# A change to a kernel

A Trainium2 kernel in Tile. Each change is traced through the code before it is run; then its result is given, and at the end why.

## The inputs

From the reference program:

~~~python
kernel_name = 'mk_conv_attn_hybrid_d4_conv_nchw256_0988f4'
~~~

The reference program's inputs, by name, type and shape:

~~~text
x: float32 [2, 256, 32, 32]
L0_conv_ln1_w: float32 [256]
L0_conv_ln1_b: float32 [256]
L0_conv_ln2_w: float32 [256]
L0_conv_ln2_b: float32 [256]
L0_conv_m1_in_w: float32 [256, 1024]
L0_conv_m1_in_b: float32 [1024]
L0_conv_m1_conv_w: float32 [512, 1, 4]
L0_conv_m1_conv_b: float32 [512]
L0_conv_m1_xproj_w: float32 [512, 48]
L0_conv_m1_dt_w: float32 [16, 512]
L0_conv_m1_dt_b: float32 [512]
L0_conv_m1_A_log: float32 [512, 16]
L0_conv_m1_D: float32 [512]
L0_conv_m1_out_w: float32 [512, 256]
L0_conv_m1_out_b: float32 [256]
L0_conv_m2_in_w: float32 [256, 1024]
L0_conv_m2_in_b: float32 [1024]
L0_conv_m2_conv_w: float32 [512, 1, 4]
L0_conv_m2_conv_b: float32 [512]
L0_conv_m2_xproj_w: float32 [512, 48]
L0_conv_m2_dt_w: float32 [16, 512]
L0_conv_m2_dt_b: float32 [512]
L0_conv_m2_A_log: float32 [512, 16]
L0_conv_m2_D: float32 [512]
L0_conv_m2_out_w: float32 [512, 256]
L0_conv_m2_out_b: float32 [256]
L1_conv_w1: float32 [128, 256, 7, 7]
L1_conv_b1: float32 [128]
L1_conv_w2: float32 [49, 128, 1, 1]
L1_conv_b2: float32 [49]
L2_attn_Wq: float32 [256, 256]
L2_attn_Wk: float32 [256, 256]
L2_attn_Wv: float32 [256, 256]
L2_attn_Wm: float32 [256, 256]
L2_attn_W1: float32 [512, 512]
L2_attn_W2: float32 [512, 256]
L2_attn_g1: float32 [256]
L2_attn_b1: float32 [256]
L2_attn_g2: float32 [256]
L2_attn_b2: float32 [256]
L2_ffn_gate_w: float32 [256, 16]
L2_ffn_gate_b: float32 [16]
L2_ffn_w1: float32 [16, 256, 512]
L2_ffn_w2: float32 [16, 256, 512]
L2_ffn_w3: float32 [16, 512, 256]
L3_attn_Wq: float32 [256, 256]
L3_attn_bq: float32 [256]
L3_attn_Wk: float32 [256, 256]
L3_attn_bk: float32 [256]
L3_attn_Wv: float32 [256, 256]
L3_attn_bv: float32 [256]
L3_ffn_gate_w: float32 [256, 16]
L3_ffn_gate_b: float32 [16]
L3_ffn_w1: float32 [16, 256, 512]
L3_ffn_w2: float32 [16, 256, 512]
L3_ffn_w3: float32 [16, 512, 256]
~~~

## The kernel

This version passes the check below. Parts that the changes do not touch are left out, as marked.

~~~python
from contextlib import ExitStack
from itertools import chain, islice
import concourse.bass as bass
import concourse.tile as tile
from concourse import mybir
from concourse.ap import dram_disjoint_views
from concourse.masks import make_identity
from concourse._compat import with_exitstack
F32 = mybir.dt.float32
I32 = mybir.dt.int32
BF16 = mybir.dt.bfloat16
AF = mybir.ActivationFunctionType
ALU = mybir.AluOpType
AX = mybir.AxisListType
PSUM = bass.MemoryType.PSUM
DRAM = bass.MemoryType.DRAM
P = 128
NB = 2
HW = 1024
W = 32
T = NB * HW
C = 256
NCC = C // P
NT = T // P
TC = 512
NCH = T // TC
TPC = TC // P
DI = 512
NDC = DI // P
NS = 16
RANK = 16
XD = RANK + 2 * NS
NTAP = 49
NE = 16
HID = 512
NG = 2 * T // P + NE - 1
SOME = 38
PART = 3
NHC = HID // P
HEADS = 8
HD = C // HEADS
EXP_LN, SILU = 6, 18
_COLS, _n = {}, 0
for _m in ("m1", "m2"):
    for _k, _w in (("in_b", 8), ("conv_w", 16), ("conv_b", 4), ("dt_b", 4), ("A_log", 64),
                   ("D", 4), ("ln_w", 2), ("ln_b", 2)):
        _COLS[f"{_m}_{_k}"] = (_n, _w)
        _n += _w
for _k, _w in (("l1_b1", 1), ("l2_g1", 2), ("l2_b1", 2), ("l3_bq", 2), ("l3_bk", 2)):
    _COLS[_k] = (_n, _w)
    _n += _w
NCOLS = _n
_ROWS, _n = {}, 0
for _k, _w in (("m1_out_b", C), ("m2_out_b", C), ("l1_b2", NTAP), ("l2_g2", C), ("l2_b2", C),
               ("l3_bv", C), ("l2_gate_b", NE), ("l3_gate_b", NE)):
    _ROWS[_k] = (_n, _w)
    _n += _w
NROWS = _n
class Net:
    def __init__(self, ctx, tc, cols, rows):
# ... lines 61 to 66 stand in the diff
        self.rows_dram = rows
        self.ident = const.tile([P, P], F32, name="ident")
        make_identity(nc, self.ident)
        self.eps5 = const.tile([P, 1], F32, name="eps5")
        nc.vector.memset(self.eps5, 1e-5)
        self.eps6 = const.tile([P, 1], F32, name="eps6")
        nc.vector.memset(self.eps6, 1e-6)
        self.one = const.tile([P, 1], F32, name="one")
        nc.vector.memset(self.one, 1.0)
        self.minus_one = const.tile([P, 1], F32, name="minus_one")
        nc.vector.memset(self.minus_one, -1.0)
        self.ones_row = const.tile([1, P], F32, name="ones_row")
        nc.vector.memset(self.ones_row, 1.0)
    def first_rows(self, pool, names):
        at, n = _ROWS[names[0]][0], sum(_ROWS[k][1] for k in names)
        rows = pool.tile([1, n], F32, name=f"rows_{names[0]}")
        self.nc.sync.dma_start(rows, self.rows_dram[at : at + n].unsqueeze(0))
        return [rows[:, _ROWS[k][0] - at : _ROWS[k][0] - at + _ROWS[k][1]] for k in names]
    def counters(self, const):
        nc = self.nc
        self.rows_from = _ROWS["l2_g2"][0]
        self.rows = const.tile([P, NROWS - self.rows_from], F32, name="rows_sb")
        nc.sync.dma_start(
            self.rows, self.rows_dram[self.rows_from : NROWS].partition_broadcast(P)
        )
        self.ones = const.tile([P, P], F32, name="ones_sq")
        nc.vector.memset(self.ones, 1.0)
        self.upper = const.tile([P, P], F32, name="upper")
        nc.gpsimd.affine_select(
            out=self.upper, in_=self.ones, compare_op=ALU.is_gt, fill=0.0, base=0,
            pattern=[[1, P]], channel_multiplier=-1,
        )
        self.restart = const.tile([P, NE, NT], F32, name="restart")
        nc.vector.memset(self.restart, 1.0)
        nc.vector.memset(self.restart[:, :, 0:1], 0.0)
        self.iota = const.tile([P, P], F32, name="iota")
        self.by128 = const.tile([P, NT], F32, name="by128")
        part = const.tile([P, 1], F32, name="part")
        place = const.tile([P, 2 * NT], F32, name="place_of")
        for out, pattern, base, by in (
            (self.iota, [[1, P]], 0, 0),
            (self.by128, [[P, NT]], 0, 0),
            (part, [[0, 1]], 0, 1),
            (place, [[P, 2 * NT]], -2 * T, 0),
        ):
            nc.gpsimd.iota(
                out, pattern, base=base, channel_multiplier=by,
                allow_small_or_imprecise_dtypes=True,
            )
        self.iota16 = const.tile([P, P], BF16, name="iota16")
        nc.vector.tensor_copy(self.iota16, self.iota)
        self.place16 = const.tile([P, 2 * NT], BF16, name="place16")
        nc.vector.tensor_copy(self.place16, place)
        self.part = part
        self.below = const.tile([P, NE], F32, name="below")
        nc.vector.tensor_scalar_add(self.below, self.iota[:, :NE], float(-NE))
    def col(self, name, i=0, n=1):
        at, w = _COLS[name]
        assert i + n <= w
        return self.cols[:, at + i : at + i + n]
    def row(self, name):
        at, w = _ROWS[name]
        at -= self.rows_from
        return self.rows[:, at : at + w]
    def rstd(self, out, var):
        self.nc.scalar.activation(out, var, AF.Ln, bias=self.eps5)
        self.nc.scalar.activation(out, out, AF.Exp, scale=-0.5)
    def functions(self, which, *after):
        with ExitStack() as order:
            for i in after:
                order.enter_context(self.tc.issue_after(i.ins))
            self.loaded = self.nc.scalar.add_instruction(
                mybir.InstLoadActFuncSet(
                    name=self.nc.get_next_instruction_name(), act_func_set_id=which,
                    ins=[], outs=[],
                )
            )
    def norm_rows(self, outs, ins, by=None):
        nc, n = self.nc, len(ins)
        mv = self.small.tile([P, n, 2], F32, tag="ln_mv", name="ln_mv")
        for i, a in enumerate(ins):
            st = self.small.tile([P, 6], F32, tag="ln_st", name="ln_st")
            nc.vector.bn_stats(out=st, in_=a)
            nc.vector.bn_aggr(out=mv[:, i, :], in_=st)
        rs = self.small.tile([P, n], F32, tag="ln_rs", name="ln_rs")
        self.rstd(rs, mv[:, :, 1])
        if by is nc.scalar:
            off = self.small.tile([P, n], F32, tag="ln_off", name="ln_off")
            nc.vector.scalar_tensor_tensor(off, mv[:, :, 0], -1.0, rs, ALU.mult, ALU.mult)
            for i, (o, a) in enumerate(zip(outs, ins)):
                nc.scalar.activation(
                    o, a, AF.Identity, scale=rs[:, i : i + 1], bias=off[:, i : i + 1]
                )
            return
        for i, (o, a) in enumerate(zip(outs, ins)):
            nc.vector.tensor_scalar(o, a, mv[:, i, 0:1], rs[:, i : i + 1], ALU.subtract, ALU.mult)
    def transposed(self, pool, tiles, cc, tag):
        ps = pool.tile([P, TC], F32, tag=tag, name=f"{tag}_t")
        for i, a in enumerate(tiles):
            self.nc.tensor.transpose(
                ps[:, i * P : (i + 1) * P], a[:, cc * P : (cc + 1) * P], self.ident
            )
        return ps
class GroupNorm:
    def __init__(self, net, pool, psum, x):
        self.net, self.pool, self.psum, self.x = net, pool, psum, x
        nc = net.nc
        self.grp = pool.tile([P, P], F32, name="gn_grp")
        nc.vector.memset(self.grp, 0.125)
        g3 = self.grp.rearrange("p (g j) -> p g j", j=8)
        nc.gpsimd.affine_select(
            out=g3, in_=g3, compare_op=ALU.is_ge, fill=0.0, base=0,
            pattern=[[-8, 16], [0, 8]], channel_multiplier=1,
        )
        nc.gpsimd.affine_select(
            out=g3, in_=g3, compare_op=ALU.is_ge, fill=0.0, base=7,
            pattern=[[8, 16], [0, 8]], channel_multiplier=-1,
        )
    def image(self, b):
        net, nc, pool, x = self.net, self.net.nc, self.pool, self.x
        n = NCC
        mv = pool.tile([P, n, 2], F32, name=f"gn_mv{b}")
        for cc in range(NCC):
            st = net.small.tile([P, 2, 6], F32, tag="gn_st", name=f"gn_st{b}{cc}")
            for h in range(2):
                nc.vector.bn_stats(out=st[:, h, :], in_=x[:, cc, b, h * 512 : (h + 1) * 512])
            nc.vector.bn_aggr(out=mv[:, cc, :], in_=st.rearrange("p h s -> p (h s)"))
        ps = self.psum.tile([P, TC], F32, tag="ht", name=f"gn_ps{b}")
        nc.tensor.matmul(ps[:, :n], lhsT=self.grp, rhs=mv[:, :, 0], start=True, stop=True)
        gm = pool.tile([P, n], F32, name=f"gn_gm{b}")
        nc.vector.tensor_copy(gm, ps[:, :n])
        d = pool.tile([P, n], F32, name=f"gn_d{b}")
        nc.vector.tensor_sub(d, mv[:, :, 0], gm)
        nc.vector.tensor_mul(d, d, d)
        nc.vector.tensor_add(d, d, mv[:, :, 1])
        ps = self.psum.tile([P, TC], F32, tag="ht", name=f"gn_ps2{b}")
        nc.tensor.matmul(ps[:, :n], lhsT=self.grp, rhs=d, start=True, stop=True)
        rs = pool.tile([P, n], F32, name=f"gn_rs{b}")
        net.rstd(rs, ps[:, :n])
        for h in range(2):
            for cc in range(NCC):
                xh = x[:, cc, b, h * TC : (h + 1) * TC]
                nc.vector.tensor_scalar(
                    xh, xh, gm[:, cc : cc + 1], rs[:, cc : cc + 1], ALU.subtract, ALU.mult
                )
class Mamba:
# ... lines 213 to 219 stand in the diff
    def __init__(self, net, m, pools, xt, x, in_w, out_w, xproj_w, dt_w):
        self.net, self.m, self.xt, self.x = net, m, xt, x
        self.wpool, self.one, self.two, self.scanp, self.dram, self.ps_mm, self.ps_da, self.ps_ht = pools
        self.weights = in_w, out_w, xproj_w, dt_w
        self.chunks = {}
        self.carry = None
        self.due, self.pre = {}, {}
    def load_in(self):
        self.in_sb = self.wpool.tile([P, NCC, DI], F32, tag="in_w", name=f"{self.m}_in_sb")
        self.net.nc.sync.dma_start(self.in_sb, self.weights[0][:, :, :DI])
    def load(self):
        net, nc, m, wpool = self.net, self.net.nc, self.m, self.wpool
        in_w, out_w, xproj_w, dt_w = self.weights
        self.xp_sb = wpool.tile([P, NDC, XD], F32, tag="xproj_w", name=f"{m}_xp_sb")
        nc.sync.dma_start(self.xp_sb, xproj_w)
        self.dt_sb = wpool.tile([RANK, DI], F32, tag="dt_w", name=f"{m}_dt_sb")
        nc.sync.dma_start(self.dt_sb, dt_w)
        self.aneg = wpool.tile([P, NDC * NS], F32, tag="aneg", name=f"{m}_aneg", bufs=2)
        with net.tc.issue_after(net.loaded.ins):
            nc.scalar.activation(self.aneg, net.col(f"{m}_A_log", 0, NDC * NS), AF.Exp)
        nc.vector.tensor_scalar_mul(self.aneg, self.aneg, -1.0)
        self.state = wpool.tile([P, NS, NDC], F32, tag="state", name=f"{m}_state", bufs=2)
    def diagonals(self):
        self.taps = self.wpool.tile(
            [P, NDC * 4, P], F32, tag="taps", name=f"{self.m}_taps"
        )
        for i in range(NDC * 4):
            self.net.nc.gpsimd.tensor_scalar_mul(
                self.taps[:, i, :], self.net.ident, self.net.col(f"{self.m}_conv_w", i)
            )
            yield
    def load_rest(self):
        net, nc, m, wpool = self.net, self.net.nc, self.m, self.wpool
        in_w, out_w, xproj_w, dt_w = self.weights
        self.gate_sb = wpool.tile([P, NCC, DI], F32, tag="gate_w", name=f"{m}_gate_sb")
        nc.sync.dma_start(self.gate_sb, in_w[:, :, DI:])
        yield
        self.out_sb = wpool.tile([P, NDC, C], F32, tag="out_w", name=f"{m}_out_sb")
        nc.sync.dma_start(self.out_sb, out_w)
        self.skip = wpool.tile([P, NDC, P], F32, tag="skip", name=f"{m}_skip")
        for dc in range(NDC):
            nc.gpsimd.tensor_scalar_mul(self.skip[:, dc, :], net.ident, net.col(f"{m}_D", dc))
        yield
    @staticmethod
    def first(j):
        return j % (HW // TC) == 0
    def enter(self, j):
        net, nc, m, one = self.net, self.net.nc, self.m, self.one
        tok = slice(j * TC, (j + 1) * TC)
        pre = one.tile([P, NDC, 3 + TC], F32, tag="pre", name=f"{m}_pre_{j}")
        self.pre[j] = pre
        if self.first(j):
            nc.gpsimd.memset(pre[:, :, 0:3], 0.0)
        else:
            nc.gpsimd.tensor_copy(pre[:, :, 0:3], self.carry)
        for mc in range(NDC):
            ps = self.ps_mm.tile([P, TC], F32, tag="mm", name=f"{m}_in_{j}_{mc}")
            for kc in range(NCC):
                nc.tensor.matmul(
                    ps, lhsT=self.in_sb[:, kc, mc * P : (mc + 1) * P], rhs=self.xt[:, kc, tok],
                    start=(kc == 0), stop=(kc == NCC - 1),
                )
            nc.scalar.activation(pre[:, mc, 3:], ps, AF.Identity, bias=net.col(f"{m}_in_b", mc))
            if mc == NDC - 1 and not self.first(j + 1):
                self.carry = self.wpool.tile(
                    [P, NDC, 3], F32, tag="carry", name=f"{m}_carry_{j}", bufs=2
                )
                nc.gpsimd.tensor_copy(self.carry, pre[:, :, TC : TC + 3])
            yield
    def front(self, j, alone=False):
        net, nc, m, one, two = self.net, self.net.nc, self.m, self.one, self.two
        eng = nc.vector if alone else nc.gpsimd
        pre = self.pre.pop(j)
        xs = two.tile([P, NDC, TC], F32, tag="xs", name=f"{m}_xs_{j}", bufs=3)
        silus = []
        for dc in range(NDC):
            b = net.col(f"{m}_conv_b", dc)
            if alone and dc % 2:
                nc.vector.tensor_scalar(
                    xs[:, dc, :], pre[:, dc, 0:TC], net.col(f"{m}_conv_w", dc * 4), b,
                    ALU.mult, ALU.add,
                )
                for k in range(1, 4):
                    nc.vector.scalar_tensor_tensor(
                        xs[:, dc, :], pre[:, dc, k : k + TC],
                        net.col(f"{m}_conv_w", dc * 4 + k), xs[:, dc, :], ALU.mult, ALU.add,
                    )
                silus.append(nc.scalar.activation(xs[:, dc, :], xs[:, dc, :], AF.Silu))
                continue
            ps = self.ps_mm.tile([P, TC], F32, tag="mm", name=f"{m}_conv_{j}_{dc}")
            for k in range(4):
                nc.tensor.matmul(
                    ps, lhsT=self.taps[:, dc * 4 + k, :], rhs=pre[:, dc, k : k + TC],
                    start=(k == 0), stop=(k == 3),
                )
                if k == 1:
                    yield
            silus.append(nc.scalar.activation(
                xs[:, dc, :], ps, AF.Silu if alone else AF.Identity, bias=b
            ))
# ... lines 320 to 328 stand in the diff
            nc.tensor.matmul(
                ps[:XD, :], lhsT=self.xp_sb[:, dc, :], rhs=xs[:, dc, :],
                start=(dc == 0), stop=(dc == NDC - 1),
            )
            if dc == 1:
                yield
        nc.scalar.copy(xd, ps[:XD, :])
        bd = self.dram.tile([NS, TC], F32, tag="bd", name=f"{m}_bd_{j}")
        nc.scalar.dma_start(bd, xd[RANK : RANK + NS, :])
        yield
        ct = two.tile([P, TPC, NS], F32, tag="ct", name=f"{m}_ct_{j}")
        ps = self.ps_mm.tile([P, TC], F32, tag="mm", name=f"{m}_ct_ps_{j}")
        for i in range(TPC):
            nc.tensor.transpose(
                ps[:, i * XD : (i + 1) * XD], xd[:, i * P : (i + 1) * P], net.ident[:XD, :XD]
            )
        nc.scalar.copy(
            ct, ps[:, : TPC * XD].rearrange("p (i k) -> p i k", k=XD)[:, :, RANK + NS :]
        )
        yield
        delta = two.tile([P, NDC, TC], F32, tag="delta", name=f"{m}_delta_{j}")
        du = two.tile([P, NDC, TC], F32, tag="du", name=f"{m}_du_{j}")
        free = one.tile([P, NDC, TC], F32, tag="gate", name=f"{m}_e_{j}")
        if alone:
            e, ln = free, self.tail(f"{m}_ln_{j}")[:, : NDC * TC]
            ln = ln.rearrange("p (d t) -> p d t", t=TC)
            parts = [slice(dc, dc + 1) for dc in range(NDC)]
        else:
            parts = [slice(0, 2), slice(2, NDC)]
        for a in parts:
            if not alone:
                eb, lb = free[:, :2], free[:, 2:]
            else:
                eb, lb = e[:, a], ln[:, a]
            for k, dc in enumerate(range(a.start, a.stop)):
                pool, tag = (self.ps_ht, "ht") if alone and dc else (self.ps_mm, "mm")
                ps = pool.tile([P, TC], F32, tag=tag, name=f"{m}_dt_{j}_{dc}")
                nc.tensor.matmul(
                    ps, lhsT=self.dt_sb[:, dc * P : (dc + 1) * P], rhs=xd[:RANK, :],
                    start=True, stop=True,
                )
                b = net.col(f"{m}_dt_b", dc)
                nc.scalar.activation(eb[:, k, :], ps, AF.Abs, bias=b)
                if alone:
                    nc.vector.tensor_scalar(delta[:, dc, :], ps, b, 0.0, ALU.add, ALU.max)
                else:
                    nc.scalar.activation(delta[:, dc, :], ps, AF.Relu, bias=b)
                yield
            with net.tc.issue_after(net.loaded.ins):
                nc.scalar.activation(eb, eb, AF.Exp, scale=-1.0)
            yield
            nc.scalar.activation(lb, eb, AF.Ln, bias=net.one)
            yield
            w = du[:, a, :]
            if alone:
                nc.vector.tensor_scalar(w, eb, 1.0, -1.0, ALU.add, ALU.add)
            else:
                nc.scalar.activation(w, eb, AF.Identity, bias=net.one)
                yield
                nc.scalar.activation(w, w, AF.Identity, bias=net.minus_one)
            eng.tensor_sub(w, eb, w)
            yield
            eng.tensor_add(lb, lb, w)
            yield
            eng.tensor_add(delta[:, a, :], delta[:, a, :], lb)
            yield
            eng.tensor_mul(w, delta[:, a, :], xs[:, a, :])
            yield
        self.chunks[j] = xs, bd, ct, delta, du
    def scan(self, j, before, between, start=False, last=False):
        net, nc, m, scanp = self.net, self.net.nc, self.m, self.scanp
        xs, bd, ct, delta, du = self.chunks[j]
        state, first = self.state, self.first(j)
        ya = self.two.tile([P, TPC, DI], F32, tag="ya", name=f"{m}_ya_{j}")
        yb = self.one.tile([P, TPC, DI], F32, tag="yb", name=f"{m}_yb_{j}")
        self.chunks[j] = xs, ya, yb
        G = 2
        half = [P, G, TC]
        def keep(n, hs):
            for g, h in enumerate(hs):
                nc.scalar.copy(state[:, n, g * G : (g + 1) * G], h[:, :, TC - 1])
        def rest(n, hs):
            for i in range(TPC):
                ps = self.ps_ht.tile([P, DI], F32, tag="ht", name=f"{m}_ht_{j}_{n}_{i}")
                for dc in range(NDC):
                    nc.tensor.transpose(
                        ps[:, dc * P : (dc + 1) * P], hs[dc // G][:, dc % G, i * P : (i + 1) * P],
                        net.ident,
                    )
                yield
                c = ct[:, i, n : n + 1]
                to = {0: ya, self.ASIDE: yb}.get(n)
                if n in self.ADDED:
                    if i == 0:
                        aside = self.tail(f"{m}_s_{j}_{n}")[:, : TPC * DI]
                        self.due[n + self.LATER] = yb, aside.rearrange("p (i d) -> p i d", d=DI)
                    to = self.due[n + self.LATER][1]
                if to is not None:
                    nc.scalar.activation(to[:, i, :], ps, AF.Copy, scale=c)
                else:
                    nc.vector.scalar_tensor_tensor(
                        ya[:, i, :], ps, c, ya[:, i, :], ALU.mult, ALU.add
                    )
                if i == 0 and first:
                    keep(n, hs)
        for n in range(NS):
            if n in self.due:
                nc.gpsimd.dma_start(*self.due.pop(n), accum_op=ALU.add)
            b = scanp.tile([P, TC], F32, tag="b", name=f"{m}_b_{j}_{n}", bufs=4)
            nc.sync.dma_start(b, bd[n].partition_broadcast(P))
            hs = []
            for g in range(NDC // G):
                h = scanp.tile(half, F32, tag="h", name=f"{m}_h_{j}_{n}_{g}", bufs=6)
                made = (nc.vector if start and n == 0 else nc.gpsimd).tensor_mul(
                    h, du[:, g * G : (g + 1) * G, :], b.unsqueeze(1).to_broadcast(half)
                )
                hs.append(h)
            self.product = made
            for dc in range(NDC):
                da = self.ps_da.tile([P, TC], F32, tag="da", name=f"{m}_da_{j}_{n}_{dc}")
                i = dc * NS + n
                with net.tc.issue_after(net.loaded.ins):
                    net.decayed = nc.scalar.activation(
                        da, delta[:, dc, :], AF.Exp, scale=self.aneg[:, i : i + 1]
                    )
                h = hs[dc // G][:, dc % G, :]
                nc.vector.tensor_tensor_scan(
                    h, da, h, 0.0 if first else state[:, n, dc : dc + 1], ALU.mult, ALU.add
                )
                next(before, None)
                if n or dc:
                    next(between, None)
            before = chain(before, rest(n, hs))
        for _ in between:
            pass
        self.due = {} if last else {self.LATER - 1: (ya, yb)}
# ... lines 465 to 471 stand in the diff
        gate = self.one.tile([P, NDC, TC], F32, tag="gate", name=f"{m}_gate_{j}")
        for dc in range(NDC):
            ps = self.ps_mm.tile([P, TC], F32, tag="mm", name=f"{m}_g_{j}_{dc}")
            for kc in range(NCC):
                nc.tensor.matmul(
                    ps, lhsT=self.gate_sb[:, kc, dc * P : (dc + 1) * P], rhs=xt[:, kc, tok],
                    start=(kc == 0), stop=(kc == NCC - 1),
                )
            nc.scalar.activation(
# ... lines 481 to 490 stand in the diff
                x = tail[:, (2 + cc) * TC : (3 + cc) * TC]
                at = j % (HW // TC) * TC
                nc.sync.dma_start(x, self.x[j // (HW // TC), cc, :, at : at + TC])
                nc.gpsimd.tensor_scalar_add(x, x, net.col(f"{m}_ln_b", cc))
                nc.gpsimd.tensor_add(xt[:, cc, tok], xt[:, cc, tok], x)
                yield
        if not last:
            sums = sums[:1]
        for dc in range(NDC):
            ps = self.ps_mm.tile([P, TC], F32, tag="mm", name=f"{m}_y_{j}_{dc}")
            nc.tensor.matmul(
                ps, lhsT=self.skip[:, dc, :], rhs=y[:, dc, :], start=True, stop=False
            )
            for k, ya in enumerate(sums):
                for i in range(TPC):
                    nc.tensor.matmul(
                        ps[:, i * P : (i + 1) * P], lhsT=ya[:, i, dc * P : (dc + 1) * P],
                        rhs=net.ident, start=False, stop=(k == len(sums) - 1 and i == TPC - 1),
                    )
            nc.vector.tensor_mul(y[:, dc, :], ps, gate[:, dc, :])
            yield
        found = []
        for i in range(TPC):
            if i % 2 == 0:
                ps = self.ps_mm.tile([P, TC], F32, tag="mm", name=f"{m}_out_{j}_{i}")
            a = ps[:, i % 2 * C : (i % 2 + 1) * C]
            nc.tensor.matmul(
                a, lhsT=net.ones_row, rhs=self.out_b, start=True, stop=False
            )
            for dc in range(NDC):
                nc.tensor.matmul(
                    a, lhsT=y[:, dc, i * P : (i + 1) * P], rhs=self.out_sb[:, dc, :],
                    start=False, stop=(dc == NDC - 1),
                )
            found.append(a)
            yield
        if not last:
            tail = self.tail(f"{m}_tail_{j}")
        tiles = [tail[:, i * C : (i + 1) * C] for i in range(TPC)]
        net.norm_rows(tiles, found, nc.scalar)
        yield
        for cc in range(NCC):
            ps = net.transposed(self.ps_mm, tiles, cc, "mm")
            if last:
                nc.vector.scalar_tensor_tensor(
                    xt[:, cc, tok], ps, net.col(f"{m}_ln_w", cc), xt[:, cc, tok],
                    ALU.mult, ALU.add,
                )
                yield
                continue
            r = tail[:, (2 + 2 * cc) * TC : (3 + 2 * cc) * TC]
            nc.scalar.activation(
                r, ps, AF.Identity, scale=net.col(f"{m}_ln_w", cc), bias=net.col(f"{m}_ln_b", cc)
            )
            nc.gpsimd.tensor_add(xt[:, cc, tok], xt[:, cc, tok], r)
            if self.x is not None:
                x = tail[:, (3 - cc) * TC : (4 - cc) * TC]
                at = j % (HW // TC) * TC
                nc.sync.dma_start(x, self.x[j // (HW // TC), cc, :, at : at + TC])
                nc.gpsimd.tensor_add(xt[:, cc, tok], xt[:, cc, tok], x)
            yield
def paced(n, parts):
    taken = [0] * len(parts)
    for slot in range(n):
        for i, (steps, many, first, end) in enumerate(parts):
            while taken[i] < many and slot >= first + (end - first) * taken[i] / many:
                next(steps, None)
                taken[i] += 1
        yield
    for steps, *_ in parts:
        for _ in steps:
            pass
def both(a, b, n):
    for i, _ in enumerate(a):
        if i % n == n - 1:
            next(b, None)
    for _ in b:
        pass
def layer0(net, x, x_dram, m1, m2, load_image, taps, conv_dram, lg):
    tc, nc = net.tc, net.nc
    with (
        tc.tile_pool(name="m_w", bufs=1) as wpool,
        tc.tile_pool(name="m_one", bufs=1) as one,
        tc.tile_pool(name="m_two", bufs=2) as two,
        tc.tile_pool(name="m_scan", bufs=2) as scanp,
        tc.tile_pool(name="m_dram", bufs=2, space=DRAM) as dram,
        tc.tile_pool(name="m_mm", bufs=2, space=PSUM) as ps_mm,
        tc.tile_pool(name="m_ht", bufs=3, space=PSUM) as ps_ht,
        ExitStack() as last,
    ):
        ps_da = last.enter_context(tc.tile_pool(name="m_da", bufs=3, space=PSUM))
        xt = x.rearrange("p c b t -> p c (b t)")
        pools = (wpool, one, two, scanp, dram, ps_mm, ps_da, ps_ht)
        blocks = [
            Mamba(net, "m1", pools, xt, None, *m1), Mamba(net, "m2", pools, xt, x_dram, *m2)
        ]
        norm = GroupNorm(net, wpool, ps_ht, x)
        blocks[0].load_in()
        blocks[0].load()
        for _ in blocks[0].diagonals():
            pass
        load_image()
        for _ in blocks[0].load_rest():
            pass
        rows = net.first_rows(wpool, ["m1_out_b", "m2_out_b"])
        for m, r in zip(blocks, rows):
            m.out_b = r
        norm.image(0)
        def behind(m, steps):
            while True:
                with tc.issue_after(m.product.ins):
                    if next(steps, steps) is steps:
                        return
                yield
        units = [(m, j) for m in blocks for j in range(NCH)]
        norm.image(1)
        for _ in chain(units[0][0].enter(0), units[0][0].front(0, alone=True)):
            pass
# ... lines 609 to 615 stand in the diff
            for a, k in units[u + 1 : u + 2]:
                if k == 0:
                    a.load()
                fronts.append(a.front(k))
                if u == 0:
                    steps.append((a.enter(k), Mamba.ENTER, 0, 10))
            enters = []
            for a, k in units[u + 2 : u + 3]:
# ... lines 624 to 630 stand in the diff
            steps += [(rest, 1, 37, 38)]
            steps += [(f, Mamba.STEPS, 35, 63) for f in fronts]
            steps += [(b, 4, 36, 50) for b in done]
            steps += [(e, Mamba.ENTER, 44, 62) for e in enters]
            steps += [(b, 3, 54, 62) for b in done]
            steps += [(rest, 1, 62, 63)]
            if u + 1 < len(units):
                n = 9 if u else 12
                steps += [(islice(aside, n), n, 40, 63)]
            else:
                last.close()
                m.ps_da = last.enter_context(tc.tile_pool(name="m_da2", bufs=2, space=PSUM))
                ps_acc = last.enter_context(tc.tile_pool(name="m_acc", bufs=1, space=PSUM))
                def place(u):
                    pool, tag, w = {
                        3: (one, "pre", TC + 3), 0: (two, "xs", TC), 1: (two, "delta", TC),
                        2: (two, "du", TC),
                    }[u]
                    a = pool.tile(
                        [P, NDC, w], F32, tag=tag, name=f"early_{u}",
                        bufs=3 if tag == "xs" else None,
                    )
                    return taps.load(u, a.rearrange("p d t -> p (d t)"))
                pair = {u: place(u) for u in taps.ORDER}
                def early():
                    for k in range(2):
                        a = ps_acc.tile([P, TC], F32, tag="acc", name=f"early_acc{k}")
                        acc = {k: taps.bank(a)}
# ... lines 659 to 665 stand in the diff
            done = [own]
        for _ in before:
            pass
        for _ in islice(done[0], 2):
            pass
        acc = {2: taps.bank(ps_ht.tile([P, TC], F32, tag="ht", name="early_acc2"))}
        both(taps.convolve(0, pair, acc), done[0], 3)
        taps.read(acc, lg)
class Taps:
    def __init__(self, net, pool, keep, x, w1, w2):
        self.net, self.pool, self.keep, self.w1 = net, pool, keep, w1
        self.x = x.rearrange("p c b (h w) -> p c b h w", w=W)
        self.bias = keep.tile([2 * NTAP, 1], F32, name="taps_bias")
        nc = net.nc
        self.w2_sb = pool.tile([P, NTAP], F32, tag="w2", name="w2_sb", bufs=1)
        nc.scalar.dma_start(self.w2_sb, w2)
    def make(self, psum, dram):
        net, nc, pool = self.net, self.net.nc, self.pool
        self.made = [dram.tile([P, 14, NTAP], F32, name=f"taps_{u}") for u in range(7)]
        parts = [(u, k) for u in range(7) for k in range(0, 14, 4)]
        loaded = []
        def load():
            u, k = parts[len(loaded)]
            n = min(4, 14 - k)
            w = pool.tile([P, 4, P], F32, tag="w1", name=f"w1_{u}_{k}", bufs=3)
            nc.sync.dma_start(
                w[:, :n, :], self.w1[:, u, k // NCC : (k + n) // NCC].rearrange("p v c o -> p (v c) o")
            )
            loaded.append(w)
        load()
        load()
        for i, (u, k) in enumerate(parts):
            if len(loaded) < len(parts):
                load()
            w = loaded[i]
            n = min(4, 14 - k)
            ps = psum.tile([P, TC], F32, tag="mm", name=f"w1t_{u}_{k}")
            for a in range(n):
                nc.tensor.transpose(ps[:, a * P : (a + 1) * P], w[:, a, :], net.ident)
            wt = pool.tile([P, TC], F32, tag="w1t", name=f"w1ts_{u}_{k}", bufs=1)
            nc.scalar.copy(wt[:, : n * P], ps[:, : n * P])
            yield
            ps = psum.tile([P, TC], F32, tag="mm", name=f"taps_ps_{u}_{k}")
            for a in range(n):
                nc.tensor.matmul(
                    ps[:, a * NTAP : (a + 1) * NTAP], lhsT=wt[:, a * P : (a + 1) * P],
                    rhs=self.w2_sb, start=True, stop=True,
                )
            out = pool.tile([P, 4, NTAP], F32, tag="taps", name=f"taps_sb_{u}_{k}", bufs=3)
            nc.scalar.copy(
                out[:, :n, :], ps[:, : n * NTAP].rearrange("p (i t) -> p i t", t=NTAP)
            )
            nc.sync.dma_start(self.made[u][:, k : k + n, :], out[:, :n, :])
            yield
        b2, = net.first_rows(pool, ["l1_b2"])
        nc.vector.memset(self.bias, 0.0)
        ps = psum.tile([P, TC], F32, tag="mm", name="bias_ps")
        nc.tensor.matmul(
            ps[:NTAP, 0:1], lhsT=self.w2_sb, rhs=net.col("l1_b1"), start=True, stop=False
        )
        nc.tensor.matmul(
            ps[:NTAP, 0:1], lhsT=b2, rhs=net.ones_row[:, 0:1], start=False, stop=True
        )
        nc.vector.tensor_copy(self.bias[:NTAP, :], ps[:NTAP, 0:1])
        yield
    ORDER = (3, 0, 1, 2)
    def load(self, u, flat):
        nc = self.net.nc
        w = flat[:, : 28 * NTAP].rearrange("p (a k t) -> p a k t", k=2, t=NTAP)
        if u == 3:
            nc.gpsimd.memset(w[:, :, 1, :], 0.0)
        for k in range(2):
            if u + 4 * k < 7:
                nc.sync.dma_start(w[:, :, k, :], self.made[u + 4 * k])
        return w.rearrange("p a k t -> p a (k t)")
    @staticmethod
    def bank(tile):
        return tile[: 2 * NTAP, :].rearrange("p (r c) -> p r c", c=W)
    def convolve(self, b, pair, acc):
        nc = self.net.nc
# ... lines 746 to 780 left out
def layer1(ctx, net, x, t, taps, lg0):
    tc, nc = net.tc, net.nc
    per = HW // P
    H = W // 2
    one = ctx.enter_context(tc.tile_pool(name="c_one", bufs=1))
    two = ctx.enter_context(tc.tile_pool(name="c_two", bufs=2))
# ... lines 787 to 790 left out
    ):
# ... lines 792 to 821 left out
        def turn(b):
            xk[b] = one.tile([P, per, C], F32, tag="xk", name=f"xk{b}")
            for q in range(per):
                ps = ps2.tile([P, TC], F32, tag="a", name=f"xk_{b}_{q}", bufs=2)
                r = q % 4 * 4
                for cc in range(NCC):
                    xs = two.tile([P, 4, 2, H], F32, tag="xs", name=f"xs_{b}_{q}_{cc}")
                    nc.gpsimd.tensor_copy(xs, x6[:, cc, b, q // 4, r : r + 4])
                    nc.tensor.transpose(
                        ps[:, cc * P : (cc + 1) * P], xs.rearrange("p r c h -> p (r c h)"),
# ... lines 832 to 914 left out
def linear_attention(net, t, weigh, then, wq, wkv, wm, w1, w2):
    tc, nc = net.tc, net.nc
    per = HW // P
    with (
        tc.tile_pool(name="a_one", bufs=1) as one,
        tc.tile_pool(name="a_two", bufs=2) as two,
# ... lines 921 to 924 left out
    ):
        sb = []
        for name, a in (("wkv", wkv), ("wq", wq), ("wm", wm), ("w1", w1), ("w2", w2)):
            s = one.tile(list(a.shape), F32, name=f"{name}_sb")
            nc.sync.dma_start(s, a)
            sb.append(s)
# ... lines 931 to 947 left out
                ps = net.transposed(ps_mm, tiles, cc, "mm")
# ... lines 949 to 978 left out
            ps = ps_mm.tile([P, TC], F32, tag="mm", name=f"kvt_{b}")
# ... lines 980 to 983 left out
            ps = ps_mm.tile([P, TC], F32, tag="mm", name=f"kvm_{b}")
# ... lines 985 to 1018 left out
                ps = ps_mm.tile([P, TC], F32, tag="mm", name=f"mg_{j}_{i}")
# ... lines 1020 to 1028 left out
                ps = net.transposed(ps_mm, tiles, cc, "mm")
# ... lines 1030 to 1076 left out
        self.net, self.pool = net, pool
# ... lines 1078 to 1080 left out
        net, nc, pool = self.net, self.net.nc, self.pool
# ... lines 1082 to 1084 left out
                ps = psum.tile([P, TC], F32, tag="mm", name=f"w{s}t_{ec}")
# ... lines 1086 to 1096 left out
            ps = psum.tile([P, TC], F32, tag="mm", name=f"scores_{n}")
# ... lines 1098 to 1103 left out
            ps = psum.tile([P, TC], F32, tag="mm", name=f"scores_c_{n}")
# ... lines 1105 to 1111 left out
def softmax_attention(net, t, combine, then, scores):
# ... lines 1113 to 1115 left out
    with (
        tc.tile_pool(name="s_one", bufs=1) as one,
        tc.tile_pool(name="s_two", bufs=2) as two,
# ... lines 1119 to 1129 left out
            ps = [ps_mm.tile([P, TC], F32, tag="mm", name=f"zt_{j}_{cc}") for cc in range(NCC)]
# ... lines 1131 to 1148 left out
                ps = ps_mm.tile([P, TC], F32, tag="mm", name=f"q_{j}_{n}")
# ... lines 1150 to 1158 left out
                ps = ps_mm.tile([P, TC], F32, tag="mm", name=f"v_{i}")
# ... lines 1160 to 1192 left out
                ps = ps_mm.tile([P, TC], F32, tag="mm", name=f"pt_{i}_{half}")
# ... lines 1194 to 1201 left out
            ps = ps_mm.tile([P, TC], F32, tag="mm", name=f"av_{i}")
# ... lines 1203 to 1217 left out
        self.net, self.layer, self.t, self.pool = net, layer, t, pool
# ... lines 1219 to 1226 left out
        net, nc, layer, pool = self.net, self.net.nc, self.layer, self.pool
# ... lines 1228 to 1236 left out
            ps = net.transposed(psum, tiles, cc, "mm")
            nc.scalar.copy(zt[:, cc, : n * P], ps[:, : n * P])
        ps = psum.tile([P, TC], F32, tag="mm", name=f"{layer}_g_{lo}")
# ... lines 1240 to 1256 left out
        net, nc, pool = self.net, self.net.nc, self.pool
# ... lines 1258 to 1272 left out
def combine(net, gate, t, j, pool, n=TPC, functions=None):
    nc, layer = net.nc, gate.layer
    y = pool.tile([P, 2, TPC, C], F32, tag="yl", name=f"{layer}_yl_{j}")
    for i in range(0, TPC, n):
        for k, eng in enumerate((nc.sync, nc.scalar)):
            at = k * T + j * TC + i * P
            issued = eng.dma_start(
                y[:, k, i : i + n],
                gate.yd[at : at + n * P, :].rearrange("(i p) c -> p i c", p=P),
            )
            if functions and j == i == 0 and eng is nc.scalar:
                net.functions(functions, issued)
    for i in range(TPC):
        ti = j * TPC + i
        for k in range(2):
            nc.vector.scalar_tensor_tensor(
                t[:, ti, :], y[:, k, i, :], gate.weight[:, k, ti : ti + 1], t[:, ti, :],
# ... lines 1290 to 1293 left out
def route(net, one, ps_mm, hot, weight):
# ... lines 1295 to 1299 left out
    rank = ps_mm.tile([P, TC], F32, tag="mm", name="rank")
    nc.tensor.matmul(rank[:, : NT * NE], lhsT=net.upper, rhs=flat, start=True, stop=True)
    count = ps_mm.tile([P, TC], F32, tag="mm", name="count")
# ... lines 1303 to 1311 left out
    steps = one.tile(es, F32, name="steps")
    nc.vector.tensor_tensor(
        steps, cum[:, :, NT - 1 : NT].to_broadcast(es),
# ... lines 1315 to 1317 left out
    nc.vector.tensor_reduce(groups, steps, AX.X, ALU.add)
# ... lines 1319 to 1330 left out
    slot = one.tile([P, 2, NT], F32, name="slot")
# ... lines 1332 to 1351 left out
    inv = ps_mm.tile([P, TC], F32, tag="mm", name="inv")
    q = n // 4
    for k in range(n):
        if k % q == 0:
            last = nc.vector.tensor_tensor(
# ... lines 1357 to 1369 left out
    with net.tc.issue_after(last.ins):
# ... lines 1371 to 1384 left out
    net.functions(SILU, nc.scalar.activation(e, e, AF.Exp))
# ... lines 1386 to 1389 left out
def experts(net, layer, gate, w_all, aside=lambda psum: ()):
    tc, nc = net.tc, net.nc
    with (
        tc.tile_pool(name=f"{layer}_w", bufs=4) as wpool,
        tc.tile_pool(name=f"{layer}_one", bufs=1) as one,
        tc.tile_pool(name=f"{layer}_two", bufs=2) as two,
# ... lines 1396 to 1402 left out
    ):
        zd = gate.zd
        yd = dram_disjoint_views(gate.yd, NG)
        expert, used, source, target = gate.route(one, ps_mm)
# ... lines 1407 to 1429 left out
        def up(g, xt, w):
            w12 = w[:, 0:8, :].rearrange("p (s k h) c -> p s k (h c)", s=2, k=NCC)
            h = []
            for s in range(2):
# ... lines 1434 to 1441 left out
                h.append(ps)
            hid = two.tile([P, HID], F32, tag="hid", name=f"hid_{g}")
            nc.scalar.activation(hid, h[0], AF.Silu)
# ... lines 1445 to 1459 left out
        def run(first, end, ahead=()):
# ... lines 1461 to 1464 left out
            xt, last = turned(first, loaded[first][0]), None
            for g in range(first, end + 1):
# ... lines 1467 to 1472 left out
                if g > first:
                    down(g - 1, last, loaded[g - 1][1])
                last = hid
# ... lines 1476 to 1483 left out
def conv_attn_hybrid(ctx: ExitStack, tc: tile.TileContext, a: dict, out: bass.AP):
    nc = tc.nc
    net = Net(ctx, tc, a["cols"], a["rows"])
# ... lines 1487 to 1490 left out
    with tc.tile_pool(name="conv_w", bufs=2) as convw:
# ... lines 1492 to 1504 left out
    with (
        tc.tile_pool(name="counters", bufs=1) as counters,
        tc.tile_pool(name="gate", bufs=2) as gpool,
        tc.tile_pool(name="gate_dram", bufs=1, space=DRAM) as gdram,
    ):
        with ExitStack() as first:
            weigh = layer1(first, net, x, t, taps, lg)
            net.counters(counters)
            gates = [Gate(net, n, t, a[f"{n}_gate_w"], gpool, gdram) for n in ("l2", "l3")]
            linear_attention(
                net, t, weigh, gates[0].chunk,
                *[a[f"l2_{k}"] for k in ("wq", "wkv", "wm", "w1", "w2")]
            )
        with tc.tile_pool(name="scores", bufs=1) as spool:
            scores = Scores(net, spool, a["l3_wqkv"])
            experts(net, "l2", gates[0], a["l2_experts"], scores.make)
            softmax_attention(
                net, t, lambda *a: combine(net, gates[0], t, *a, EXP_LN), gates[1].chunk,
                scores,
            )
        experts(net, "l3", gates[1], a["l3_experts"])
# ... lines 1526 to 1529 left out
        ):
            for b in range(NB):
                o = [sb.tile([P, HW], F32, tag=f"o{cc}", name=f"out_{b}_{cc}") for cc in range(NCC)]
                for a in range(2):
                    for _ in combine(net, gates[1], t, 2 * b + a, ypool, 1 if b == a else 2):
# ... lines 1535 to 1537 left out
                        ps = net.transposed(ps_f, tiles, cc, "mm")
# ... lines 1539 to 1608 left out
~~~

## The check

Each version is built for the chip and then run in the instruction-level simulator with its race detector on. The run must end, and the outputs must be finite and agree with the reference within bounds. A version can fail by a data race, a semaphore race, a deadlock, NaN or inf, wrong values, a read of memory that it has not written, or a refusal by the build. The simulator fills memory that was never written with NaN and refuses most reads of bytes that still belong to an earlier tile. Tile gives a tile its slot at its first write; tiles of one tag take their slots in the order in which the code first writes them, while other ready work may be reordered; a deadlock over slots is found when the kernel is built. The race detector takes semaphore waits and drains, with what follows from them, as order. Queue order serves between TensorE's matmuls and transposes, except in the row-tile case below; on another engine it does not order a compute instruction's write after an earlier compute instruction's read, whatever the distance. It also counts as data races, when nothing orders them, two engines on one PSUM bank and 32-partition quadrant, reads included; two matmuls from different row tiles of one tiling mode into one bank and quadrant; and two Pool instructions in which different Q7 cores both read or both write the same 16 partitions, the cores being counted from each operand's start partition. A wait on an engine's compute instruction covers its earlier compute instructions. Most reads of SBUF or PSUM bytes last written under another tensor's name are refused, padding included.

## Change 1, to the kernel above

~~~diff
--- before.py
+++ after.py
@@ -61,6 +61,7 @@
         self.tc, self.nc = tc, tc.nc
         nc = self.nc
         const = ctx.enter_context(tc.tile_pool(name="const", bufs=1))
+        self.gates = []
         self.small = ctx.enter_context(tc.tile_pool(name="small", bufs=4))
         self.cols = const.tile([P, NCOLS], F32, name="cols_sb")
         self.functions(EXP_LN, nc.scalar.dma_start(self.cols, cols))
@@ -213,7 +214,6 @@
     ASIDE = 2
     ADDED = 4, 7, 10
     LATER = 3
-    GATED = 9
     ENTER = 4
     HEAD = 12
     STEPS = 18
@@ -320,9 +320,12 @@
             yield
         if not alone:
             with net.tc.issue_after(net.decayed.ins):
-                silus.append(nc.scalar.activation(xs, xs, AF.Silu))
-            yield
+                for a in (*net.gates, xs):
+                    silus.append(nc.scalar.activation(a, a, AF.Silu))
+            net.gates.clear()
         net.functions(EXP_LN, *silus)
+        if not alone:
+            yield
         xd = two.tile([XD, TC], F32, tag="xd", name=f"{m}_xd_{j}")
         ps = self.ps_mm.tile([P, TC], F32, tag="mm", name=f"{m}_xd_ps_{j}")
         for dc in range(NDC):
@@ -465,7 +468,7 @@
         return before
     def tail(self, name):
         return self.one.tile([P, 5 * TC], F32, tag="tail", name=name)
-    def back(self, j, last=False):
+    def back(self, j, last=False, joined=True):
         net, nc, m, xt = self.net, self.net.nc, self.m, self.xt
         y, *sums = self.chunks.pop(j)
         tok = slice(j * TC, (j + 1) * TC)
@@ -481,10 +484,13 @@
                 gate[:, dc, :], ps, AF.Identity, bias=net.col(f"{m}_in_b", NDC + dc)
             )
             yield
-        with net.tc.issue_after(net.decayed.ins):
-            silu = nc.scalar.activation(gate, gate, AF.Silu)
-        net.functions(EXP_LN, silu)
-        yield
+        if joined:
+            net.gates.append(gate)
+        else:
+            with net.tc.issue_after(net.decayed.ins):
+                silu = nc.scalar.activation(gate, gate, AF.Silu)
+            net.functions(EXP_LN, silu)
+            yield
         if last:
             tail = self.tail(f"{m}_tail_{j}")
             for cc in range(NCC):
@@ -609,7 +615,8 @@
         before, done = iter(()), []
         aside = taps.make(ps_mm, conv_dram)
         for u, (m, j) in enumerate(units):
-            steps = [(b, Mamba.GATED, 0, 35) for b in done]
+            joined = u + 1 < len(units)
+            steps = [(b, NDC, 0, 19) for b in done]
             if u:
                 m.due.update(units[u - 1][0].due)
             fronts = []
@@ -624,7 +631,9 @@
                 if k == 0:
                     a.load_in()
                 enters.append(a.enter(k))
-            steps += [(f, Mamba.HEAD, 0 if u else 10, 32) for f in fronts]
+            steps += [(f, Mamba.HEAD - 3, 0 if u else 10, 25) for f in fronts]
+            steps += [(b, NDC + (not joined), 25 if joined else 19, 35) for b in done]
+            steps += [(f, 3, 25, 33) for f in fronts]
             if u == NCH - 2:
                 steps.append((behind(m, blocks[1].diagonals()), NDC * 4, 24, 40))
             rest = m.load_rest() if u and j == 0 else iter(())
@@ -659,7 +668,7 @@
                         yield from taps.convolve(0, pair, acc)
                         taps.read(acc, lg)
                 steps += [(early(), 112, 3, 63)]
-            own = m.back(j, u + 1 == len(units))
+            own = m.back(j, u + 1 == len(units), u + 2 < len(units))
             if u + 1 == len(units):
                 steps += [(islice(own, 5), 5, 44, 58)]
             before = m.scan(j, before, paced(63, steps), u == 0, u + 1 == len(units))
~~~

### Trace

1. The hunks in order.
 - `Net.__init__`: new Python list `self.gates`. No memory.
 - `GATED = 9` is removed from `Mamba`.
 - `front`: for `alone=False`, Silu runs in place on every tile in `net.gates` and then on `xs`, and the list is cleared. The yield moves to after `net.functions(EXP_LN, *silus)`.
 - `back` signature: new argument `joined=True`.
 - `back` body: when joined, the gate (pool `one`, tag "gate", bufs=1) is appended to `net.gates` instead of getting its own Silu, table load and yield.
 - `layer0`: the pacing of `back` becomes `NDC` steps in slots 0 to 19.
 - `layer0`: `front`'s head is split into 9 steps before slot 25 and 3 in slots 25 to 33; `back` gets `NDC + (not joined)` more steps.
 - `own = m.back(j, u + 1 == len(units), u + 2 < len(units))`.

2. Is the joined flag consistent? There are 2 blocks of NCH = 4 units, so 8 units. `back` of unit u is stepped during unit u+1, where `front` of unit u+2 also runs. For u = 0 to 5, `u + 2 < 8` is True and a front exists. For u = 6, `back` runs during u = 7, which has no front, and the flag is False. In u = 7 the local `joined = u + 1 < len(units)` is also False. The two agree.

3. Do the yield counts add up? The old `front` head has 2 yields for each of 4 dc (8), then silu (9), `dc == 1` (10), bd (11) and ct (12), which is HEAD = 12. The new head has 8, then the join (9), then three more, so the split 9 + 3 has the right total. The old `back` has 4 gate yields, 1 Silu and 4 y yields, which is 9 = GATED. The joined `back` has 4 + 4, and the parts give `NDC` then `NDC`. The totals match; where the boundary falls is another question.

4. On which next is `net.gates.append(gate)` executed? The gate loop ends each trip with `yield`. The first next runs dc = 0 and stops at its yield; the fourth runs dc = 3 and stops at that yield, still inside the loop. The append lies after the loop, so it runs on the fifth next. The part `(b, NDC, 0, 19)` allows four nexts, at slots 0, 5 (4.75), 10 (9.5) and 15 (14.25). The fifth belongs to `(b, NDC + (not joined), 25 if joined else 19, 35)`, whose first next is at slot 25.

5. On which slot does `front` join? Its part is `(f, 9, 0, 25)` for u > 0. Nexts 1 to 8 stop at the eight conv yields. The ninth, with `taken` = 8, needs slot >= 25*8/9 = 22.2, so slot 23. That next runs `for a in (*net.gates, xs)` and `net.gates.clear()`. Slot 23 comes before slot 25, so the gate being produced in this unit is not in the list when the join runs.

6. Trips by hand.
 - u = 0: `done` is empty, the list is empty, and the join of front(1) touches `xs` alone.
 - u = 1: back(0) writes gate_0 at slots 0, 5, 10 and 15. The join of front(2) at slot 23 sees an empty list. At slot 25 the fifth next of back(0) appends gate_0 and in the same next runs `nc.vector.tensor_mul(y[:, dc, :], ps, gate[:, dc, :])` for dc = 0. The other three multiplies follow by slot 35. Gate_0 is multiplied without Silu.
 - u = 2: back(1) writes gate_1 at slots 0 to 15. The join of front(3) at slot 23 finds [gate_0] and issues Silu in place on gate_0, a unit late.
 On values alone this would be wrong output. The late access also has to be held against the slot of tag "gate".

7. Who else needs that slot? Tag "gate" in pool `one` has one buffer. `front` takes `free = one.tile([P, NDC, TC], F32, tag="gate", name=f"{m}_e_{j}")`, first written by `nc.scalar.activation(eb[:, k, :], ps, AF.Abs, bias=b)`. For front(2) this happens in u = 1 in the part `(f, Mamba.STEPS, 35, 63)`. So the first writes of the tag run gate_0 (u = 1, slot 0), e_2 (u = 1, slot 35), gate_1 (u = 2, slot 0). Before the change, gate_0's last accessor was the fourth multiply, at or before slot 35, with the STEPS part after it; e_2 could then take the slot.

8. What releases gate_0 now? A tile's release depends on all its accessors. The late Silu reads and writes gate_0, so it is an accessor, and e_2 cannot be written before it has run.

9. Can that Silu run before e_2 is written? It is issued inside `with net.tc.issue_after(net.decayed.ins)`. At slot 23 of u = 2, `net.decayed` is an Exp of scan(2): `nc.scalar.activation(da, delta[:, dc, :], AF.Exp, scale=...)`, with `delta` from `self.chunks[2]`. Both instructions are on ScalarE, so the edge puts the Silu behind that Exp. The Exp reads delta_2, whose final value comes from `eng.tensor_add(delta[:, a, :], delta[:, a, :], lb)` in front(2). There `eb, lb = free[:, :2], free[:, 2:]`, both of them halves of e_2.

10. The circle: e_2's slot waits for gate_0's release; the release waits for the late Silu; the Silu waits for a decay Exp of scan(2); that Exp waits for delta_2; delta_2 waits for e_2. Could reordering break it? Every link is a data dependency, the explicit edge or the slot, and the tag's only buffer cannot serve both tiles. No choice of ready work escapes. Gate_1 queues behind e_2 as well.

11. Could the tile simply be overwritten, making this a stale read? That would need e_2 to get the slot while gate_0 still has an accessor to come, which the release rule of step 8 excludes. The fault shows while slots are being allotted, at build time.

12. The remaining places.
 - The moved yield only merges the start of `xd` into a later next; `net.functions(EXP_LN, *silus)` still takes all the Silus.
 - Silu in place on an SBUF gate tile is a legal ScalarE operand.
 - Function tables: the Trainium skill (ScalarE: Activation LUTs) says a function missing from the active set does not fault but writes a wrong result. The gate's Silu shares one switch with the Silu of `xs`, so no new danger appears there.
 - No buffer grows, so no space sum is needed.
 - For u = 7, back(6) is not joined: 4 nexts, then 5 with its own Silu in the first, which is sound.

13. Weighing: the missing Silu of step 6 would give wrong values, but only in a kernel that runs. The slot cycle of step 10 holds on every schedule and is met when the kernel is built, so it comes first. The forecast is a deadlock over the one "gate" slot.

Verdict before the run: it deadlocks (chance of passing: 3 in 100).

### Result

The version deadlocked.

~~~text
DeadlockException: Deadlock detected!
Tile m2_skip_5143 (needed by I-5144, InstTensorScalarPtr from kernel.py::261) is waiting for a slot of tag 'skip' of pool 'm_w' (bufs=1); all of that tag's slots are held by m1_skip_154.
Tile m2_in_sb_2187 (needed by I-2188, InstDMACopy from kernel.py::229) is waiting for a slot of tag 'in_w' of pool 'm_w' (bufs=1); all of that tag's slots are held by m1_in_sb_121.
Tile m2_xp_sb_3192 (needed by I-3193, InstDMACopy from kernel.py::234) is waiting for a slot of tag 'xproj_w' of pool 'm_w' (bufs=1); all of that tag's slots are held by m1_xp_sb_123.
Tile m2_dt_sb_3194 (needed by I-3195, InstDMACopy from kernel.py::236) is waiting for a slot of tag 'dt_w' of pool 'm_w' (bufs=1); all of that tag's slots are held by m1_dt_sb_125.
Tile m2_gate_sb_4692 (needed by I-4693, InstDMACopy from kernel.py::255) is waiting for a slot of tag 'gate_w' of pool 'm_w' (bufs=1); all of that tag's slots are held by m1_gate_sb_150.
Tile m2_out_sb_5141 (needed by I-5142, InstDMACopy from kernel.py::258) is waiting for a slot of tag 'out_w' of pool 'm_w' (bufs=1); all of that tag's slots are held by m1_out_sb_152.
Tile w1_2_4_1891 (needed by I-1892, InstDMACopy from kernel.py::700) is waiting for a slot of tag 'w1' of pool 'conv_w' (bufs=3); all of that tag's slots are held by w1_1_12_1195, w1_1_8_1124, w1_2_0_1796.
Tile m2_pre_0_2859 (needed by I-2860, InstMemset from kernel.py::272) is waiting for a slot of tag 'pre' of pool 'm_one' (bufs=1); all of that tag's slots are held by m1_pre_3_1865.
Tile m1_e_2_1722 (needed by I-1725, InstActivation from kernel.py::374) is waiting for a slot of tag 'gate' of pool 'm_one' (bufs=1); all of that tag's slots are held by m1_gate_0_1259.
Tile m1_dt_2_1_1751 (needed by I-1752, InstMatmult from kernel.py::369) is waiting for a slot of tag 'mm' of pool 'm_mm' (bufs=2); all of that tag's slots are held by m1_dt_2_0_1723, m1_out_0_0_1736.
[cut]
~~~

## Trying a fix

Steps 4 to 10 found this: m1_e_2_1722 waits for the one slot of tag 'gate' in pool 'm_one', held by m1_gate_0_1259. A repair must run the append by the fourth next, before the join. The message is cut; its other printed waits give no different cause.

~~~diff
--- before.py
+++ after.py
@@ -484,8 +484,8 @@
                 gate[:, dc, :], ps, AF.Identity, bias=net.col(f"{m}_in_b", NDC + dc)
             )
-            yield
-        if joined:
-            net.gates.append(gate)
-        else:
+            if joined and dc == NDC - 1:
+                net.gates.append(gate)
+            yield
+        if not joined:
             with net.tc.issue_after(net.decayed.ins):
                 silu = nc.scalar.activation(gate, gate, AF.Silu)
~~~

The fourth next, at slot 15, now appends the gate; the join at slot 23 applies Silu, and the multiplies start at slot 25 and end by slot 33, before e takes the slot from 35. The yields stay 4 + 4, and the unjoined path is unchanged. The remaining risk is the two 'mm' buffers between slots 25 and 33, where the y tiles share them with `front`'s xd and ct tiles. That fits, so a pass is likely. Chance of passing: 90 in 100.

The patched version passed the check.

The run confirms that the slot cycle is gone and the outputs agree with the reference; the patched version was not run on a chip. The patch cures the fault. It adds no wait of its own and keeps the shared Silu and table load, so no part of the change is given up. The two-buffer 'mm' worry did not come true. The sentence that a repair must run the append by the fourth next is too strict: a `yield` right after the append, with five nexts of `back` paced before slot 23 and the multiplies after it, would also put the join between the append and the first multiply.

## Why change 1 failed

Tile frees a slot only after every accessor of its tile, those issued later in the code included. That rule, with the single buffer of tag "gate", decides the case. Before the change `back` issued the gate's Silu itself, ahead of its own multiplies, so no accessor of the gate came after them and e_2 could follow.

The trace in hindsight. The forecast was right. Steps 4, 5 and 7 to 10 decided it. Recounted: 4.75, 9.5 and 14.25 give slots 5, 10 and 15; 25*8/9 = 22.2 gives slot 23; the fifth next falls in slot 25.

Step 12 is false in one place: "only merges the start of `xd` into a later next". The start of `xd` stays in the tenth next, as before; what moves is the table load, from the tenth next into the ninth.

The second fault, step 6's multiply without Silu, never showed, since the build stopped at the deadlock. The patched version does not have it: the append in slot 15 puts Silu, in slot 23, before the first multiply in slot 25. No deciding step rested on left-out lines.

To carry over. When a change hands a tile from one paced generator to another through a list, count which `next` runs the append and which runs the drain: code after a loop's last `yield` waits for one more `next`, and a late accessor can close a slot cycle when its tag has too few buffers, here one, for the tiles that must be live together.
